# Reordering the last three tiles of a pipelined convolution and expert-FFN kernel, with a second transpose bank and the final store split over two DMA queues

A Trainium2 kernel in raw Bass, reviewed for correctness before it was run.

## The reference

~~~python
import numpy as np
import jax
import jax.numpy as jnp
def _softmax(x, axis=-1):
    return jax.nn.softmax(x, axis=axis)
def _gelu(x):
    return jax.nn.gelu(x, approximate=True)
def _silu(x):
    return jax.nn.silu(x)
def _sigmoid(x):
    return jax.nn.sigmoid(x)
def _layernorm(x, axis=-1, eps=1e-05):
    m = jnp.mean(x, axis=axis, keepdims=True)
    v = jnp.var(x, axis=axis, keepdims=True)
    return (x - m) / jnp.sqrt(v + eps)
def _scatter_add(tgt, idx, src, axis=0):
    return tgt.at[idx].add(src)
def _segment_sum(src, seg, n):
    return jax.ops.segment_sum(src, seg, n)
kernel_name = 'mk_adaln_ffn_d1_seqx_r8_29704f'
def setup_inputs(seed: int=0):
    np.random.seed(seed)
    _w = jnp.asarray
    def _rec_inputs():
        import jax
        import jax.numpy as jnp
        _rk = jax.random.key(seed)
        x = -0.000125 + 0.9999 * jax.random.normal(jax.random.fold_in(_rk, 1), (128, 32, 512), jnp.float32)
        _lenS = 32 - jax.random.randint(jax.random.fold_in(_rk, 7), (128,), 0, max(1, 32 // 4) + 1, jnp.int32)
        _lenS2 = 32 - jax.random.randint(jax.random.fold_in(_rk, 8), (128,), 0, max(1, 32 // 4) + 1, jnp.int32)
        cond_128 = 0.0061147 + 1.02565 * jax.random.normal(jax.random.fold_in(_rk, 11), (128, 128), jnp.float32)
        fside_S_0 = -0.022604 + 0.987366 * jax.random.normal(jax.random.fold_in(_rk, 12), (32,), jnp.float32)
        return (x, cond_128, fside_S_0)
    x, cond_128, fside_S_0 = _rec_inputs()
    def _L0_cond_setup():
        import jax, jax.numpy as jnp
        import numpy as np
        from jax import lax
        N, C_IN, L = (32, 32, 512)
        C_OUT, K, GROUPS = (32, 9, 4)
        C_DIM, PAD, STRIDE = (128, 4, 1)
        key = jax.random.key(seed)
        k1, k2, k3, k4, k5 = jax.random.split(key, 5)
        x = jax.random.normal(k1, (N, C_IN, L), dtype=jnp.float32)
        c = jax.random.normal(k2, (N, C_DIM), dtype=jnp.float32)
        weight = jax.random.normal(k3, (C_OUT, C_IN // GROUPS, K), dtype=jnp.float32)
        c_weight = jax.random.normal(k4, (C_OUT, C_DIM), dtype=jnp.float32)
        bias = jax.random.normal(k5, (C_OUT,), dtype=jnp.float32)
        return {'x': x, 'c': c, 'weight': weight, 'c_weight': c_weight, 'bias': bias}
    _L0_cond_all = _L0_cond_setup()
    _L0_cond_in = {k: v for k, v in _L0_cond_all.items() if k in ('weight', 'c_weight')}
    del _L0_cond_all
    def _L0_ffn_setup():
        import jax, jax.numpy as jnp
        import numpy as np
        SCALING = 32.0 / 16.0
        key = jax.random.key(seed)
        ks = jax.random.split(key, 7)
        B, T, D, O, R, E = (4, 256, 512, 512, 16, 8)
        x = jax.random.normal(ks[0], (B, T, D), dtype=jnp.float32)
        base_W = jax.random.normal(ks[1], (O, D), dtype=jnp.float32) * D ** (-0.5)
        base_b = jax.random.normal(ks[2], (O,), dtype=jnp.float32) * 0.01
        router_W = jax.random.normal(ks[3], (2 * E - 1, D), dtype=jnp.float32) * D ** (-0.5)
        router_b = jax.random.normal(ks[4], (2 * E - 1,), dtype=jnp.float32) * 0.01
        A = jax.random.normal(ks[5], (E, R, D), dtype=jnp.float32) * D ** (-0.5)
        Bm = jax.random.normal(ks[6], (E, O, R), dtype=jnp.float32) * R ** (-0.5)
        assigned_idx = 0
        others = [i for i in range(E) if i != assigned_idx]
        expert_map = jnp.array([assigned_idx] * E + others, dtype=jnp.int32)
        return {'x': x, 'base_W': base_W, 'base_b': base_b, 'router_W': router_W, 'router_b': router_b, 'A': A, 'B': Bm, 'expert_map': expert_map}
    _L0_ffn_all = _L0_ffn_setup()
    _L0_ffn_in = {k: v for k, v in _L0_ffn_all.items() if k in ('base_W', 'base_b', 'router_W', 'router_b', 'A', 'B', 'expert_map')}
    del _L0_ffn_all
    return {'x': x, 'cond_128': cond_128, 'fside_S_0': fside_S_0, 'L0_cond_weight': _L0_cond_in['weight'], 'L0_cond_c_weight': _L0_cond_in['c_weight'], 'L0_ffn_base_W': _L0_ffn_in['base_W'], 'L0_ffn_base_b': _L0_ffn_in['base_b'], 'L0_ffn_router_W': _L0_ffn_in['router_W'], 'L0_ffn_router_b': _L0_ffn_in['router_b'], 'L0_ffn_A': _L0_ffn_in['A'], 'L0_ffn_B': _L0_ffn_in['B'], 'L0_ffn_expert_map': _L0_ffn_in['expert_map']}
def reference(x, cond_128, fside_S_0, L0_cond_weight, L0_cond_c_weight, L0_ffn_base_W, L0_ffn_base_b, L0_ffn_router_W, L0_ffn_router_b, L0_ffn_A, L0_ffn_B, L0_ffn_expert_map):
    import jax
    import jax.numpy as jnp
    def _L0_cond_ref(x, c, weight, c_weight, bias):
        import jax, jax.numpy as jnp
        import numpy as np
        from jax import lax
        N, C_IN, L = (32, 32, 512)
        C_OUT, K, GROUPS = (32, 9, 4)
        C_DIM, PAD, STRIDE = (128, 4, 1)
        out = lax.conv_general_dilated(x, weight, window_strides=(STRIDE,), padding=[(PAD, PAD)], dimension_numbers=('NCH', 'OIH', 'NCH'), feature_group_count=GROUPS)
        ctx = jnp.einsum('nd,od->no', c, c_weight)
        out = out + ctx[:, :, None] + bias[None, :, None]
        return out
    def _L0_ffn_ref(x, base_W, base_b, router_W, router_b, A, B, expert_map):
        import jax, jax.numpy as jnp
        import numpy as np
        SCALING = 32.0 / 16.0
        E = A.shape[0]
        base_out = jnp.einsum('btd,od->bto', x, base_W) + base_b
        logits = jnp.einsum('btd,nd->btn', x, router_W) + router_b
        probs = jax.nn.softmax(logits, axis=-1)
        topk_p, topk_i = jax.lax.top_k(probs, E)
        mapped = expert_map[topk_i]
        onehot = (mapped[..., None] == jnp.arange(E)).astype(x.dtype)
        w = jnp.einsum('btk,btke->bte', topk_p, onehot)
        h = jnp.einsum('btd,erd->bter', x, A)
        lora = jnp.einsum('bter,eor->bto', h * w[..., None], B) * SCALING
        return base_out + lora
    x = x + _L0_ffn_ref(_L0_cond_ref(x, cond_128, L0_cond_weight, L0_cond_c_weight, fside_S_0), L0_ffn_base_W, L0_ffn_base_b, L0_ffn_router_W, L0_ffn_router_b, L0_ffn_A, L0_ffn_B, L0_ffn_expert_map)
    return x
_drawn_inputs = setup_inputs
def setup_inputs(seed=0):
    import zlib
    import numpy as np
    out = dict(_drawn_inputs(seed))
    spreads = {}
    factors = {'L0_ffn_base_b': 64.0, 'L0_ffn_router_b': 49.948}
    for name, (base, spread) in spreads.items():
        noise = np.random.default_rng([zlib.crc32(name.encode()), seed]).standard_normal(out[name].shape)
        drawn = base * np.exp(spread * noise) if base else spread * noise
        out[name] = jnp.asarray(drawn.astype(out[name].dtype))
    for name, factor in factors.items():
        out[name] = (out[name] * factor).astype(out[name].dtype)
    return out
~~~

## The kernel before

This version passed the check below.

~~~python
from contextlib import ExitStack
import concourse.bass as bass
from concourse import mybir
F32 = mybir.dt.float32
BF16 = mybir.dt.bfloat16
F32R = mybir.dt.float32r
I32 = mybir.dt.int32
ALU = mybir.AluOpType
ACT = mybir.ActivationFunctionType
AX_X = mybir.AxisListType.X
P = 128
N, C, L = 128, 32, 512
TAPS, GROUPS, PAD = 9, 4, 4
E, R = 8, 16
ROUTES = 2 * E - 1
TOP = E
LORA_SCALE = 32.0 / 16.0
LOWEST = -3.0e38
Q = P // C
TILES = N // Q
HALVES = 2
CH = C // HALVES
PAIR = 2 * Q
BP = P // CH
M = L // BP
MI = M + 1
BLOCKS = 2
MK = M // 2
TERMS = 3
START = 2
RUNS = BP // 2
HR = E * R
FRONT = HR + ROUTES + 1
WIDE = FRONT + L
BANK = 512
HALF = L // 2
XRING = 4
URING = 4
FIRST_UNIT = START * HALVES
UNROLL = 4
WARM_UP, WARM_BETWEEN, WARM_END = 9, 7, 4
def build(nc, x_start, x_even, x_odd, x_rows, conv_w, cond, wide_w, up_w, biases, expert_map, out):
    ctx = ExitStack()
    with ctx:
        def sb(name, shape, dt=F32):
            return ctx.enter_context(nc.sbuf_tensor(name, shape, dt))
        def pb(name, shape):
            return ctx.enter_context(nc.psum_tensor(name, shape, F32))
        def sem(name):
            return ctx.enter_context(nc.semaphore(name))
        conv_sb = sb("conv_sb", [P, HALVES, BLOCKS, P])
        conv_sum = sb("conv_sum", [P, HALVES, P])
        conv_hi = sb("conv_hi", [P, HALVES, BLOCKS + 1, P], F32R)
        conv_lo = sb("conv_lo", [P, HALVES, BLOCKS + 1, P], F32R)
        cond_in_sb = sb("cond_in_sb", [P, N + HALVES * P + HALVES])
        cond_t_sb = cond_in_sb[:, 0:N]
        cond_w_sb = cond_in_sb[:, N:N + HALVES * P].rearrange("p (h q) -> p h q", h=HALVES)
        conv_b_sb = cond_in_sb[:, N + HALVES * P:]
        cond_sb = sb("cond_sb", [P, HALVES, N])
        wide_sb = sb("wide_sb", [P, RUNS, WIDE])
        wide_hi = sb("wide_hi", [P, RUNS, WIDE], F32R)
        wide_lo = sb("wide_lo", [P, RUNS, WIDE], F32R)
        biases_sb = sb("biases_sb", [P, L + ROUTES])
        base_b_sb = biases_sb[:, 0:L]
        router_b_sb = biases_sb[:, L:]
        up_sb = sb("up_sb", [P, L])
        up_hi = sb("up_hi", [P, L], F32R)
        up_lo = sb("up_lo", [P, L], F32R)
        map_i = sb("map_i", [P, ROUTES], I32)
        map_f = sb("map_f", [P, ROUTES])
        is_expert = sb("is_expert", [P, E, ROUTES])
        ident = sb("ident", [P, P])
        zeros = sb("zeros", [P, L], BF16)
        zero_exp = sb("zero_exp", [P, 1])
        x_in = [sb(f"x_in{i}", [P, HALVES, PAIR, MI]) for i in range(START)]
        x_hi = [sb(f"x_hi{i}", [P, HALVES, PAIR, MI], F32R) for i in range(START)]
        x_lo = [sb(f"x_lo{i}", [P, HALVES, PAIR, MI], F32R) for i in range(START)]
        even = [sb(f"even{i}", [P, PAIR, MK + 1]) for i in range(URING)]
        terms = [sb(f"terms{i}", [P, TERMS, PAIR, MK]) for i in range(URING)]
        terms_hi = [sb(f"terms_hi{i}", [P, TERMS, PAIR, MK], F32R) for i in range(2)]
        terms_lo = [sb(f"terms_lo{i}", [P, TERMS, PAIR, MK], F32R) for i in range(2)]
        common = sb("common", [P, PAIR, MK])
        y_rows = [sb(f"y_rows{i}", [P, HALVES, PAIR, M]) for i in range(2)]
        xr = [sb(f"xr{i}", [P, L]) for i in range(XRING)]
        y = [sb(f"y{i}", [P, RUNS, P]) for i in range(2)]
        y_hi = [sb(f"y_hi{i}", [P, RUNS, P], F32R) for i in range(2)]
        y_lo = [sb(f"y_lo{i}", [P, RUNS, P], F32R) for i in range(2)]
        logits = [sb(f"logits{i}", [P, ROUTES]) for i in range(2)]
        minus_best = [sb(f"minus_best{i}", [P, 1]) for i in range(2)]
        top = [sb(f"top{i}", [P, TOP]) for i in range(2)]
        exps = [sb(f"exps{i}", [P, ROUTES]) for i in range(2)]
        total = [sb(f"total{i}", [P, 1]) for i in range(2)]
        inv = [sb(f"inv{i}", [P, 1]) for i in range(2)]
        spread = [sb(f"spread{i}", [P, E, ROUTES]) for i in range(2)]
        expert_w = [sb(f"expert_w{i}", [P, E]) for i in range(2)]
        hw = [sb(f"hw{i}", [P, E * R]) for i in range(2)]
        hw_hi = [sb(f"hw_hi{i}", [P, P], F32R) for i in range(2)]
        hw_lo = [sb(f"hw_lo{i}", [P, P], F32R) for i in range(2)]
        conv_banks = pb("conv_banks", [P, 2, BANK])
        conv_ps = conv_banks[:, :, :].rearrange("p h (n m) -> p h n m", m=M)
        own_ps = conv_banks[:, 0, :].rearrange("p (a n k) -> p a n k", a=2, k=MK)
        common_ps = conv_banks[:, 1, 0:PAIR * MK].rearrange("p (n k) -> p n k", k=MK)
        hwt_bank = pb("hwt_bank", [P, BANK])
        hwt_ps = hwt_bank[:, 0:P]
        odd_bank = pb("odd_bank", [P, BANK])
        odd_ps = odd_bank[:, 0:PAIR * MK].rearrange("p (n k) -> p n k", k=MK)
        wide_ps = [pb(f"wide_ps{i}", [P, 2, BANK]) for i in range(2)]
        first_ps = wide_ps[0][:, :, 0:Q * M].rearrange("p h (n m) -> p h n m", m=M)
        cond_ps = odd_bank[:, 0:HALVES * N].rearrange("p (h n) -> p h n", h=HALVES)
        conv_w_in = sem("conv_w_in")
        cond_in = sem("cond_in")
        wide_in = [sem(f"wide_in{i}") for i in range(RUNS // 2)]
        up_in = sem("up_in")
        biases_in = sem("biases_in")
        map_in = sem("map_in")
        zeros_ready = sem("zeros_ready")
        conv_hi_ready = sem("conv_hi_ready")
        conv_lo_ready = sem("conv_lo_ready")
        conv_summed = sem("conv_summed")
        conv_sum_hi_ready = sem("conv_sum_hi_ready")
        conv_sum_lo_ready = sem("conv_sum_lo_ready")
        x_first_in = sem("x_first_in")
        x_second_in = sem("x_second_in")
        x_third_in = sem("x_third_in")
        x_hi_first = sem("x_hi_first")
        x_hi_ready = sem("x_hi_ready")
        x_lo_first = sem("x_lo_first")
        first_done = sem("first_done")
        y_rows_first = sem("y_rows_first")
        cond_summed = sem("cond_summed")
        cond_biased = sem("cond_biased")
        wide_hi_ready = sem("wide_hi_ready")
        wide_lo_ready = sem("wide_lo_ready")
        up_hi_ready = sem("up_hi_ready")
        up_lo_ready = sem("up_lo_ready")
        map_ready = sem("map_ready")
        ident_zeroed = sem("ident_zeroed")
        ident_ready = sem("ident_ready")
        terms_loaded = [sem(f"terms_loaded{i}") for i in range(URING)]
        xr_loaded = [sem(f"xr_loaded{i}") for i in range(XRING)]
        stored = [sem(f"stored{i}") for i in range(XRING)]
        odd_ready = sem("odd_ready")
        differences_ready = sem("differences_ready")
        terms_hi_ready = sem("terms_hi_ready")
        terms_lo_ready = sem("terms_lo_ready")
        common_done = sem("common_done")
        common_ready = sem("common_ready")
        conv_done = sem("conv_done")
        y_rows_ready = sem("y_rows_ready")
        y_ready = sem("y_ready")
        y_hi_ready = sem("y_hi_ready")
        y_lo_ready = sem("y_lo_ready")
        front_done = sem("front_done")
        linear_done = sem("linear_done")
        logits_ready = sem("logits_ready")
        top_ready = sem("top_ready")
        best_ready = sem("best_ready")
        exps_ready = sem("exps_ready")
        inv_ready = sem("inv_ready")
        rest_ready = sem("rest_ready")
        weight_ready = sem("weight_ready")
        spread_ready = sem("spread_ready")
        expert_w_ready = sem("expert_w_ready")
        hw_ready = sem("hw_ready")
        hwt_done = sem("hwt_done")
        hw_hi_ready = sem("hw_hi_ready")
        hw_lo_ready = sem("hw_lo_ready")
        out_done = sem("out_done")
        xr_biased = sem("xr_biased")
        out_added = sem("out_added")
        def steps_of(eng, step):
            for t in range(UNROLL):
                step(t, t, t // 2)
            with eng.Fori(1, TILES // UNROLL - 2) as group:
                for k in range(UNROLL):
                    step(group * UNROLL + k, k, group * (UNROLL // 2) + k // 2)
            for t in range(TILES - 2 * UNROLL, TILES + 1):
                step(t, t % UNROLL, t // 2)
        def from_tile(t, least):
            return not isinstance(t, int) or t >= least
        def up_to_tile(t, most):
            return not isinstance(t, int) or t <= most
        def unit_of(k, p, ahead):
            pairs = (k % 2 + ahead) // 2
            return (k + ahead) % 2, p + pairs, (k // 2 + pairs) % 2
        def split_wide(eng, ops, runs):
            for r in runs:
                eng.wait_ge(wide_hi_ready, r + 1)
                ops.tensor_tensor(wide_lo[:, r, :], wide_sb[:, r, :],
                                  wide_hi[:, r, :].bitcast(F32), ALU.subtract)\
                    .then_inc(wide_lo_ready, 1)
        def sums_of(t, k):
            if isinstance(t, int) and t >= TILES - 2:
                return conv_banks[:, :, :] if t == TILES - 2 else wide_ps[0][:, :, :]
            return wide_ps[k % 2][:, :, :]
        def linear_sums(t, k):
            flat = sums_of(t, k).rearrange("p b n -> p (b n)")
            return flat[:, FRONT:FRONT + 2 * (BANK - FRONT)]\
                .rearrange("p (b n) -> p b n", b=2)[:, :, 0:HALF]
        def rest_of(t, k):
            return sums_of(t, k)[:, 0, FRONT + HALF:FRONT + HALF + ROUTES]
        def weight_of(t, k):
            return sums_of(t, k)[:, 0, FRONT + HALF + 2 * E:FRONT + HALF + 2 * E + ROUTES]
        block = ctx.enter_context(nc.Block())
        @block.sync
        def _(sync):
            sync.dma_start(x_in[0][:, :, 0:Q, :], x_start[0, :, :, 0:Q, :])\
                .then_inc(x_first_in, 16)
            sync.dma_start(cond_in_sb[:, :], cond).then_inc(cond_in, 16)
            sync.dma_start(x_in[0][:, :, Q:, :], x_start[0, :, :, Q:, :]).then_inc(x_second_in, 16)
            for r in range(0, RUNS, 2):
                sync.dma_start(wide_sb[:, r:r + 2, :], wide_w[:, r:r + 2, :])\
                    .then_inc(wide_in[r // 2], 16)
            sync.dma_start(x_in[1][:, :, :, :], x_start[1]).then_inc(x_third_in, 16)
            def load_terms(u, i):
                sync.dma_start(even[i][:, :, :], x_even[u]).then_inc(terms_loaded[i], 16)
                sync.dma_start(terms[i][:, TERMS - 1, :, :], x_odd[u])\
                    .then_inc(terms_loaded[i], 16)
            load_terms(0, 0)
            sync.dma_start(up_sb[:, :], up_w).then_inc(up_in, 16)
            load_terms(1, 1)
            sync.dma_start(xr[0][:, :], x_rows[0]).then_inc(xr_loaded[0], 16)
            load_terms(2, 2)
            sync.dma_start(xr[1][:, :], x_rows[1]).then_inc(xr_loaded[1], 16)
            load_terms(3, 3)
            def step(t, k, p):
                if from_tile(t, 2):
                    sync.wait_ge(out_added, t - 1)
                    sync.dma_start(out[t - 2], xr[(k - 2) % XRING][:, :])\
                        .then_inc(stored[(k - 2) % XRING], 16)
                if from_tile(t, 1) and up_to_tile(t, TILES - 2):
                    i = (k + 1) % XRING
                    if from_tile(t, 3):
                        sync.wait_ge(stored[i], (t - 3 - i) * 4 + 16)
                    sync.dma_start(xr[i][:, :], x_rows[t + 1]).then_inc(xr_loaded[i], 16)
                if up_to_tile(t, TILES - 9):
                    sync.wait_ge(terms_lo_ready, t + 1)
                    load_terms(t + 8 - FIRST_UNIT, k % URING)
            steps_of(sync, step)
            last = (TILES - 1) % XRING
            for b in range(2):
                columns = slice(b * HALF, (b + 1) * HALF)
                sync.wait_ge(out_added, TILES + b)
                sync.dma_start(out[TILES - 1, :, columns], xr[last][:, columns])\
                    .then_inc(stored[last], 16)
            for i in range(XRING):
                sync.wait_ge(stored[i], 16 * (TILES // XRING + (1 if i == last else 0)))
        @block.scalar
        def _(act):
            act.dma_start(conv_sb[:, :, :, :], conv_w).then_inc(conv_w_in, 16)
            act.wait_ge(zeros_ready, 1)
            nc.scalar.activation(zero_exp[:, :], zeros[:, 0:1], ACT.Exp)
            act.wait_ge(conv_w_in, 16)
            for h in range(HALVES):
                nc.scalar.activation(conv_hi[:, h, 0:BLOCKS, :], conv_sb[:, h, :, :], ACT.Copy)\
                    .then_inc(conv_hi_ready, 1)
            act.wait_ge(conv_summed, 1)
            nc.scalar.activation(conv_hi[:, :, BLOCKS, :], conv_sum[:, :, :], ACT.Copy)\
                .then_inc(conv_sum_hi_ready, 1)
            act.wait_ge(x_second_in, 16)
            nc.scalar.activation(x_hi[0][:, :, Q:, :], x_in[0][:, :, Q:, :], ACT.Copy)\
                .then_inc(x_hi_ready, 1)
            def wide_high(runs):
                for r in runs:
                    act.wait_ge(wide_in[r // 2], 16)
                    nc.scalar.activation(wide_hi[:, r, :], wide_sb[:, r, :], ACT.Copy)\
                        .then_inc(wide_hi_ready, 1)
            def exponentials(t, k):
                act.wait_ge(best_ready, t + 1)
                nc.scalar.activation(exps[k % 2][:, :], logits[k % 2][:, :], ACT.Exp,
                                     bias=minus_best[k % 2][:, 0:1],
                                     accum_out=total[k % 2][:, :]).then_inc(exps_ready, 1)
            def odd_up(u, i):
                act.wait_ge(terms_loaded[i], ((u - FIRST_UNIT - i) // URING + 1) * 32
                            if isinstance(u, int) else (u - FIRST_UNIT - i) * 8 + 32)
                if from_tile(u, FIRST_UNIT + 1):
                    act.wait_ge(differences_ready, u - FIRST_UNIT)
                nc.scalar.copy(odd_ps, terms[i][:, TERMS - 1, :, :]).then_inc(odd_ready, 1)
            def terms_high(u, i):
                act.wait_ge(differences_ready, u - FIRST_UNIT + 1)
                if from_tile(u, FIRST_UNIT + 2):
                    act.wait_ge(conv_done, u - 3)
                nc.scalar.activation(terms_hi[i % 2][:, :, :, :], terms[i][:, :, :, :], ACT.Copy)\
                    .then_inc(terms_hi_ready, 1)
            def y_high(t, k):
                act.wait_ge(y_ready, t + 1)
                if from_tile(t, 2):
                    act.wait_ge(linear_done, t - 1)
                nc.scalar.activation(y_hi[k % 2][:, :, :], y[k % 2][:, :, :], ACT.Copy)\
                    .then_inc(y_hi_ready, 1)
            def hw_high(t, k):
                if from_tile(t, 2):
                    act.wait_ge(out_done, t - 1)
                act.wait_ge(hwt_done, t + 1)
                nc.scalar.activation(hw_hi[k % 2][:, :], hwt_ps, ACT.Copy)\
                    .then_inc(hw_hi_ready, 1)
            wide_high(range(RUNS // 2))
            y_high(0, 0)
            wide_high(range(RUNS // 2, RUNS))
            act.wait_ge(x_third_in, 16)
            nc.scalar.activation(x_hi[1][:, :, :, :], x_in[1][:, :, :, :], ACT.Copy)\
                .then_inc(x_hi_ready, 1)
            y_high(1, 1)
            odd_up(FIRST_UNIT, 0)
            act.wait_ge(up_in, 16)
            nc.scalar.activation(up_hi[:, :], up_sb[:, :], ACT.Copy, scale=LORA_SCALE)\
                .then_inc(up_hi_ready, 1)
            terms_high(FIRST_UNIT, 0)
            odd_up(FIRST_UNIT + 1, 1)
            def step(t, k, p):
                if from_tile(t, 1) and up_to_tile(t, TILES - 2):
                    y_high(t + 1, k + 1)
                if from_tile(t, 1):
                    hw_high(t - 1, k - 1)
                if up_to_tile(t, TILES - 1):
                    exponentials(t, k)
                if up_to_tile(t, TILES - 6):
                    terms_high(t + 5, (k + 1) % URING)
                if up_to_tile(t, TILES - 7):
                    odd_up(t + 6, (k + 2) % URING)
            steps_of(act, step)
        @block.gpsimd
        def _(pool):
            nc.gpsimd.memset(zeros[:, :], 0.0).then_inc(zeros_ready, 1)
            nc.gpsimd.memset(ident[:, :], 0.0).then_inc(ident_zeroed, 1)
            pool.wait_ge(ident_zeroed, 1)
            nc.gpsimd.affine_select(out=ident[:, :], in_=ident[:, :], compare_op=ALU.not_equal,
                                    fill=1.0, base=0, pattern=[[-1, P]], channel_multiplier=1)\
                .then_inc(ident_ready, 1)
            pool.dma_start(map_i[:, :], expert_map.partition_broadcast(P)).then_inc(map_in, 16)
            pool.wait_ge(conv_w_in, 16)
            nc.gpsimd.tensor_tensor(conv_sum[:, :, :], conv_sb[:, :, 0, :], conv_sb[:, :, 1, :],
                                    ALU.add).then_inc(conv_summed, 1)
            pool.wait_ge(conv_sum_hi_ready, 1)
            nc.gpsimd.tensor_tensor(conv_lo[:, :, BLOCKS, :], conv_sum[:, :, :],
                                    conv_hi[:, :, BLOCKS, :].bitcast(F32), ALU.subtract)\
                .then_inc(conv_sum_lo_ready, 1)
            pool.dma_start(biases_sb[:, :], biases.partition_broadcast(P)).then_inc(biases_in, 16)
            def bias_rows(t, k):
                pool.wait_ge(xr_loaded[k], (t - k) * 4 + 16)
                nc.gpsimd.tensor_tensor(xr[k][:, :], xr[k][:, :], base_b_sb[:, :], ALU.add)\
                    .then_inc(xr_biased, 1)
            def terms_low(u, i):
                pool.wait_ge(terms_hi_ready, u - FIRST_UNIT + 1)
                nc.gpsimd.tensor_tensor(terms_lo[i % 2][:, :, :, :], terms[i][:, :, :, :],
                                        terms_hi[i % 2][:, :, :, :].bitcast(F32), ALU.subtract)\
                    .then_inc(terms_lo_ready, 1)
            def y_low(t, k):
                pool.wait_ge(y_hi_ready, t + 1)
                nc.gpsimd.tensor_tensor(y_lo[k % 2][:, :, :], y[k % 2][:, :, :],
                                        y_hi[k % 2][:, :, :].bitcast(F32), ALU.subtract)\
                    .then_inc(y_lo_ready, 1)
            split_wide(pool, nc.gpsimd, range(1))
            y_low(0, 0)
            pool.wait_ge(map_in, 16)
            nc.gpsimd.tensor_copy(map_f[:, :], map_i[:, :]).then_inc(map_ready, 1)
            pool.wait_ge(map_ready, 1)
            for e in range(E):
                nc.gpsimd.tensor_scalar(is_expert[:, e, :], map_f[:, :], float(e), None,
                                        ALU.is_equal).then_inc(map_ready, 1)
            y_low(1, 1)
            terms_low(FIRST_UNIT, 0)
            pool.wait_ge(biases_in, 16)
            def step(t, k, p):
                if up_to_tile(t, TILES - 1):
                    bias_rows(t, k)
                if from_tile(t, 1) and up_to_tile(t, TILES - 2):
                    y_low(t + 1, k + 1)
                if up_to_tile(t, TILES - 6):
                    terms_low(t + 5, (k + 1) % URING)
            steps_of(pool, step)
        @block.tensor
        def _(pe):
            def keep_warm(bank, count):
                for n in range(count):
                    nc.tensor.matmul(bank, zeros[:, 0:P], zeros[:, :], start=True, stop=True)
            def conv_first(sums, i, h, first, last):
                n = 0
                for w, a in ((conv_hi, x_hi), (conv_lo, x_hi), (conv_hi, x_lo)):
                    for b in range(BLOCKS):
                        mm = nc.tensor.matmul(sums, w[:, h, b, :],
                                              a[i][:, h, first:last, b:b + M], start=n == 0,
                                              stop=n == 3 * BLOCKS - 1)
                        n += 1
                return mm
            def conv_second_pair(h):
                pe.wait_ge(x_lo_first, h + 3)
                if h == 0:
                    pe.wait_ge(y_rows_first, 2 * HALVES)
                conv_first(conv_ps[:, h, :, :], 1, h, 0, PAIR).then_inc(conv_done, 1)
            def conv(t, k, p):
                i, h = k % 2, k % 2
                if not from_tile(t, 1):
                    pe.wait_ge(conv_sum_lo_ready, 1)
                pe.wait_ge(y_rows_ready, t + 2)
                pe.wait_ge(terms_lo_ready, t + 1)
                for j in (TERMS - 1, 0, 1):
                    sums = common_ps if j == TERMS - 1 else own_ps[:, j, :, :]
                    for w, a in ((conv_hi, terms_hi), (conv_lo, terms_hi), (conv_hi, terms_lo)):
                        mm = nc.tensor.matmul(sums, w[:, h, j, :], a[i][:, j, :, :],
                                              start=w is conv_hi and a is terms_hi,
                                              stop=a is terms_lo)
                    if j == TERMS - 1:
                        mm.then_inc(common_done, 1)
                mm.then_inc(conv_done, 1)
            FRONT_BANK, NEXT_BANK = 0, 1
            HIGH, W_REST, Y_REST = (y_hi, wide_hi), (y_hi, wide_lo), (y_lo, wide_hi)
            def linear(t, k, runs, banks=(FRONT_BANK, NEXT_BANK),
                       products=(HIGH, W_REST, Y_REST), last=(RUNS - 1, Y_REST)):
                for r in runs:
                    for product in products:
                        a, w = product
                        for b in banks:
                            columns = (0, FRONT + HALF) if b == FRONT_BANK else (FRONT + HALF, WIDE)
                            mm = nc.tensor.matmul(
                                sums_of(t, k)[:, b, 0:columns[1] - columns[0]], a[k % 2][:, r, :],
                                w[:, r, columns[0]:columns[1]],
                                start=r == 0 and product is HIGH,
                                stop=r == last[0] and product is last[1])
                return mm
            def turn_hw(t, k):
                if not from_tile(t, 1):
                    pe.wait_ge(ident_ready, 1)
                pe.wait_ge(hw_ready, t + 1)
                nc.tensor.transpose(hwt_ps, hw[k % 2][:, :], ident[:, :])\
                    .then_inc(hwt_done, 1)
            def up(t, k, groups=((FRONT_BANK, NEXT_BANK),)):
                if not from_tile(t, 1):
                    pe.wait_ge(up_lo_ready, 1)
                pe.wait_ge(hw_hi_ready, t + 1)
                for n, group in enumerate(groups):
                    for a, w in ((hw_hi, up_hi), (hw_hi, up_lo), (hw_lo, up_hi)):
                        if a is hw_lo and n == 0:
                            pe.wait_ge(hw_lo_ready, t + 1)
                        for b in group:
                            first = FRONT if b == FRONT_BANK else 0
                            mm = nc.tensor.matmul(
                                sums_of(t, k)[:, b, first:first + HALF], a[k % 2][:, :],
                                w[:, b * HALF:(b + 1) * HALF], start=False, stop=True,
                                skip_group_check=True)
                    mm.then_inc(out_done, 1)
            pe.wait_ge(zeros_ready, 1)
            keep_warm(wide_ps[1][:, 1, :], WARM_UP)
            for a in range(PAIR // Q):
                pe.wait_ge(x_lo_first, a + 1)
                for h in range(HALVES):
                    if a == 0:
                        pe.wait_ge(conv_lo_ready, h + 1)
                    sums = first_ps[:, h, :, :] if a == 0 else conv_ps[:, h, Q:, :]
                    mm = conv_first(sums, 0, h, a * Q, (a + 1) * Q)
                mm.then_inc(first_done, 1)
                if a == 0:
                    pe.wait_ge(cond_in, 16)
                    for h in range(HALVES):
                        mm = nc.tensor.matmul(cond_ps[:, h, :], cond_w_sb[:, h, :],
                                              cond_t_sb[:, :], start=True, stop=True)
                    mm.then_inc(cond_summed, 1)
            keep_warm(wide_ps[1][:, 1, :], WARM_BETWEEN)
            def first_step():
                runs = range(RUNS)
                pe.wait_ge(y_hi_ready, 1)
                for r in runs:
                    pe.wait_ge(wide_hi_ready, r + 1)
                    linear(0, 0, (r,), products=(HIGH,))
                pe.wait_ge(y_lo_ready, 1)
                linear(0, 0, runs, products=(Y_REST,), last=(RUNS - 1, W_REST))
                pe.wait_ge(wide_lo_ready, RUNS)
                for bank, done in ((FRONT_BANK, front_done), (NEXT_BANK, linear_done)):
                    linear(0, 0, runs, (bank,), (W_REST,), (RUNS - 1, W_REST)).then_inc(done, 1)
                conv_second_pair(0)
                conv_second_pair(1)
            def step(t, k, p):
                runs = range(RUNS)
                if isinstance(t, int) and t == TILES:
                    keep_warm(odd_bank[:, :], WARM_END)
                    turn_hw(t - 1, k - 1)
                    return up(t - 1, k - 1, ((FRONT_BANK,), (NEXT_BANK,)))
                if isinstance(t, int) and t == 0:
                    first_step()
                else:
                    pe.wait_ge(y_lo_ready, t + 1)
                    if from_tile(t, 2) and up_to_tile(t, TILES - 3):
                        pe.wait_ge(out_added, t - 1)
                    elif t == TILES - 2:
                        pe.wait_ge(y_rows_ready, TILES - 2)
                    linear(t, k, runs, (FRONT_BANK,)).then_inc(front_done, 1)
                    turn_hw(t - 1, k - 1)
                    linear(t, k, runs[:3], (NEXT_BANK,))
                    up(t - 1, k - 1)
                    linear(t, k, runs[3:], (NEXT_BANK,)).then_inc(linear_done, 1)
                if up_to_tile(t, TILES - 5):
                    conv(t, k, p)
            steps_of(pe, step)
        @block.vector
        def _(dve):
            def x_low_first(i, part):
                nc.vector.tensor_tensor(x_lo[i][part], x_in[i][part], x_hi[i][part].bitcast(F32),
                                        ALU.subtract).then_inc(x_lo_first, 1)
            def add_out(t, k):
                dve.wait_ge(xr_biased, t + 1)
                dve.wait_ge(out_done, t + 1)
                rows = xr[k][:, :].rearrange("p (b n) -> p b n", b=2)
                nc.vector.tensor_tensor(rows, linear_sums(t, k), rows, ALU.add)\
                    .then_inc(out_added, 1)
            def add_condition(rows, sums, c, ready):
                batches = c.shape[1]
                nc.vector.tensor_tensor(
                    rows.rearrange("p n (a k) -> p n k a", a=2),
                    sums.rearrange("p n (k a) -> p n k a", a=2),
                    c.unsqueeze(2).unsqueeze(3).to_broadcast([P, batches, MK, 2]), ALU.add)\
                    .then_inc(ready, 1)
            def condition(t, k, p):
                h, pair, i = unit_of(k, p, 3)
                dve.wait_ge(common_done, t)
                c = cond_sb[:, h, bass.ds(pair * PAIR, PAIR)]
                nc.vector.tensor_tensor(common[:, :, :], common_ps,
                                        c.unsqueeze(2).to_broadcast([P, PAIR, MK]), ALU.add)\
                    .then_inc(common_ready, 1)
                dve.wait_ge(conv_done, t + 2)
                dve.wait_ge(common_ready, t)
                nc.vector.tensor_tensor(
                    y_rows[i][:, h, :, :].rearrange("p n (a k) -> p a n k", a=2), own_ps,
                    common[:, :, :].unsqueeze(1).to_broadcast([P, 2, PAIR, MK]), ALU.add)\
                    .then_inc(y_rows_ready, 1)
            def difference(u, i):
                dve.wait_ge(odd_ready, u - FIRST_UNIT + 1)
                for j in range(2):
                    d = nc.vector.tensor_tensor(terms[i][:, j, :, :], even[i][:, :, j:j + MK],
                                                odd_ps, ALU.subtract)
                d.then_inc(differences_ready, 1)
            def choose(t, k):
                i = k % 2
                dve.wait_ge(front_done, t + 1)
                nc.vector.tensor_tensor(logits[i][:, :], sums_of(t, k)[:, 0, HR:HR + ROUTES],
                                        router_b_sb[:, :], ALU.add).then_inc(logits_ready, 1)
                dve.wait_ge(logits_ready, t + 1)
                nc.vector.tensor_reduce(minus_best[i][:, :], logits[i][:, :], AX_X, ALU.max,
                                        negate=True).then_inc(best_ready, 1)
                nc.vector.max(top[i][:, :], logits[i][:, :]).then_inc(top_ready, 1)
            def mark(t, k):
                i = k % 2
                if not from_tile(t, 1):
                    dve.wait_ge(top_ready, 1)
                nc.vector.match_replace(rest_of(t, k), top[i][:, :], logits[i][:, :], LOWEST)\
                    .then_inc(rest_ready, 1)
            def weigh(t, k):
                i = k % 2
                dve.wait_ge(exps_ready, t + 1)
                nc.vector.reciprocal(inv[i][:, :], total[i][:, :]).then_inc(inv_ready, 1)
                dve.wait_ge(rest_ready, t + 1)
                nc.vector.scalar_tensor_tensor(out=weight_of(t, k), in0=rest_of(t, k),
                                               scalar=LOWEST, in1=exps[i][:, :],
                                               op0=ALU.is_equal, op1=ALU.mult)\
                    .then_inc(weight_ready, 1)
                dve.wait_ge(weight_ready, t + 1)
                nc.vector.tensor_tensor(spread[i][:, :, :], is_expert[:, :, :],
                                        weight_of(t, k).unsqueeze(1).to_broadcast([P, E, ROUTES]),
                                        ALU.mult).then_inc(spread_ready, 1)
                dve.wait_ge(spread_ready, t + 1)
                nc.vector.tensor_reduce(expert_w[i][:, :], spread[i][:, :, :], AX_X, ALU.add)\
                    .then_inc(expert_w_ready, 1)
                if from_tile(t, 2):
                    dve.wait_ge(hwt_done, t - 1)
                dve.wait_ge(inv_ready, t + 1)
                dve.wait_ge(expert_w_ready, t + 1)
                nc.vector.scalar_tensor_tensor(
                    out=hw[i][:, :].rearrange("p (e r) -> p e r", e=E),
                    in0=sums_of(t, k)[:, 0, 0:HR].rearrange("p (e r) -> p e r", e=E),
                    scalar=inv[i][:, 0:1],
                    in1=expert_w[i][:, :].unsqueeze(2).to_broadcast([P, E, R]),
                    op0=ALU.mult, op1=ALU.mult).then_inc(hw_ready, 1)
            def turn(t, k):
                if isinstance(t, int) and t < 2:
                    dve.wait_ge(y_rows_first, HALVES * (t + 1))
                else:
                    dve.wait_ge(y_rows_ready, t - k % 2)
                if from_tile(t, 2):
                    dve.wait_ge(y_lo_ready, t - 1)
                own = slice(Q * (k % 2), Q * (k % 2) + Q)
                nc.vector.transpose(
                    y[k % 2][:, :, :].rearrange("p r (n h o) -> p h n r o", n=Q, h=HALVES),
                    y_rows[(k // 2) % 2][:, :, own, :]).then_inc(y_ready, 1)
            def hw_low(t, k):
                if up_to_tile(t, TILES - 2):
                    dve.wait_ge(top_ready, t + 2)
                dve.wait_ge(hw_hi_ready, t + 1)
                if from_tile(t, 2):
                    dve.wait_ge(out_done, t - 1)
                nc.vector.tensor_tensor(hw_lo[k % 2][:, :], hwt_ps,
                                        hw_hi[k % 2][:, :].bitcast(F32), ALU.subtract)\
                    .then_inc(hw_lo_ready, 1)
            every = slice(None)
            dve.wait_ge(x_first_in, 16)
            nc.vector.tensor_copy(x_hi[0][:, :, 0:Q, :], x_in[0][:, :, 0:Q, :])\
                .then_inc(x_hi_first, 1)
            dve.wait_ge(x_hi_first, 1)
            x_low_first(0, (every, every, slice(0, Q), every))
            for h in range(HALVES):
                dve.wait_ge(conv_hi_ready, h + 1)
                nc.vector.tensor_tensor(conv_lo[:, h, 0:BLOCKS, :], conv_sb[:, h, :, :],
                                        conv_hi[:, h, 0:BLOCKS, :].bitcast(F32), ALU.subtract)\
                    .then_inc(conv_lo_ready, 1)
            dve.wait_ge(x_hi_ready, 1)
            x_low_first(0, (every, every, slice(Q, PAIR), every))
            dve.wait_ge(cond_summed, 1)
            for h in range(HALVES):
                nc.vector.tensor_scalar(cond_sb[:, h, :], cond_ps[:, h, :], conv_b_sb[:, h:h + 1],
                                        None, ALU.add).then_inc(cond_biased, 1)
            dve.wait_ge(cond_biased, HALVES)
            for a, sums in ((0, first_ps), (1, conv_ps[:, :, Q:, :])):
                dve.wait_ge(first_done, a + 1)
                own = slice(a * Q, (a + 1) * Q)
                for h in range(HALVES):
                    add_condition(y_rows[0][:, h, own, :], sums[:, h, :, :], cond_sb[:, h, own],
                                  y_rows_first)
                turn(a, a)
            split_wide(dve, nc.vector, range(1, RUNS))
            dve.wait_ge(up_hi_ready, 1)
            nc.vector.scalar_tensor_tensor(out=up_lo[:, :], in0=up_sb[:, :], scalar=LORA_SCALE,
                                           in1=up_hi[:, :].bitcast(F32), op0=ALU.mult,
                                           op1=ALU.subtract).then_inc(up_lo_ready, 1)
            dve.wait_ge(x_hi_ready, 2)
            for h in range(HALVES):
                x_low_first(1, (every, h, every, every))
            difference(FIRST_UNIT, 0)
            for h in range(HALVES):
                dve.wait_ge(conv_done, h + 1)
                add_condition(y_rows[1][:, h, :, :], conv_ps[:, h, :, :],
                              cond_sb[:, h, PAIR:2 * PAIR], y_rows_ready)
            dve.wait_ge(biases_in, 16)
            def step(t, k, p):
                if from_tile(t, 1) and up_to_tile(t, TILES - 4):
                    condition(t, k, p)
                if up_to_tile(t, TILES - 3):
                    turn(t + 2, k + 2)
                if up_to_tile(t, TILES - 6):
                    difference(t + 5, (k + 1) % URING)
                if up_to_tile(t, TILES - 1):
                    choose(t, k)
                if from_tile(t, 1):
                    hw_low(t - 1, k - 1)
                if up_to_tile(t, TILES - 1):
                    if not from_tile(t, 1):
                        dve.wait_ge(map_ready, 1 + E)
                    mark(t, k)
                    weigh(t, k)
                if from_tile(t, 1) and up_to_tile(t, TILES - 1):
                    add_out(t - 1, (k - 1) % UNROLL)
            steps_of(dve, step)
            dve.wait_ge(xr_biased, TILES)
            for b in range(2):
                half = xr[(TILES - 1) % XRING][:, b * HALF:(b + 1) * HALF]
                dve.wait_ge(out_done, TILES + b)
                nc.vector.tensor_tensor(half, linear_sums(TILES - 1, 1)[:, b, :], half, ALU.add)\
                    .then_inc(out_added, 1)
def kernel(x, cond_128, fside_S_0, L0_cond_weight, L0_cond_c_weight, L0_ffn_base_W, L0_ffn_base_b,
           L0_ffn_router_W, L0_ffn_router_b, L0_ffn_A, L0_ffn_B, L0_ffn_expert_map):
    import numpy as np
    from concourse import bacc
    from concourse.bass_utils import run_bass_kernel_spmd
    x = np.asarray(x)
    per = C // GROUPS
    blocks = np.pad(x, ((0, 0), (0, 0), (PAD, BP - PAD)))
    blocks = blocks.reshape(N // PAIR, PAIR, HALVES, CH, MI, BP).transpose(0, 5, 3, 2, 1, 4)
    blocks = blocks.reshape(N // PAIR, P, HALVES, PAIR, MI)
    units = blocks[START:].transpose(0, 2, 1, 3, 4).reshape(-1, P, PAIR, MI)
    w = np.asarray(L0_cond_weight)
    conv = np.zeros((BP, CH, HALVES, BLOCKS, BP, CH), w.dtype)
    for b in range(BLOCKS):
        for s in range(BP):
            for r in range(BP):
                tap = BP * b + s - r
                if 0 <= tap < TAPS:
                    for g in range(GROUPS):
                        h, own = g * per // CH, slice(g * per % CH, g * per % CH + per)
                        conv[s, own, h, b, r, own] = w[g * per:(g + 1) * per, :, tap].T
    def by_output_row(a):
        a = np.asarray(a).reshape(HALVES, CH, -1)
        return np.stack([a] * BP).transpose(0, 2, 1, 3).reshape(P, HALVES, -1)
    def by_position(a):
        a = np.asarray(a).reshape(-1, MK, 2, BP // 2, 2)
        return a.transpose(3, 1, 2, 4, 0).reshape(P, RUNS, -1)
    columns = [by_position(L0_ffn_A), by_position(L0_ffn_router_W), by_position(L0_ffn_base_W)]
    columns[1] = np.pad(columns[1], ((0, 0), (0, 0), (0, FRONT - HR - ROUTES)))
    given = {
        "x_start": blocks[:START],
        "x_even": units[..., 0::2],
        "x_odd": units[..., 1::2],
        "x_rows": x.reshape(TILES, P, L),
        "conv_w": conv.reshape(P, HALVES, BLOCKS, P),
        "cond": np.concatenate([np.asarray(cond_128).T,
                                by_output_row(L0_cond_c_weight).transpose(2, 1, 0).reshape(P, -1),
                                by_output_row(fside_S_0).reshape(P, HALVES)], axis=1),
        "wide_w": np.concatenate(columns, axis=2),
        "up_w": np.asarray(L0_ffn_B).transpose(0, 2, 1).reshape(E * R, L),
        "biases": np.concatenate([L0_ffn_base_b, L0_ffn_router_b]),
        "expert_map": L0_ffn_expert_map,
    }
    nc = bacc.Bacc("TRN2", target_bir_lowering=False, num_devices=1)
    arrays, args = {}, []
    for name, a in given.items():
        a = np.ascontiguousarray(a)
        arrays[name] = a
        args.append(nc.dram_tensor(name, a.shape, mybir.dt.from_np(a.dtype),
                                   kind="ExternalInput").ap())
    out = nc.dram_tensor("out", (TILES, P, L), F32, kind="ExternalOutput").ap()
    build(nc, *args, out)
    r = run_bass_kernel_spmd(nc, [arrays], core_ids=[0])
    return r.results[0]["out"].reshape(N, C, L)
~~~

## The change

The change shortens the tail of the pipeline, where the last tiles would otherwise wait on each other in a chain. The front products of the last tile are issued while the tile before it is still in progress, so its routing runs early, and the last transposed activations go to `odd_bank`, which is free by then, instead of sharing `hwt_ps`. The scalar and vector engines take the last tile's softmax and weights ahead of the previous tile's splits. The two halves of the last output row block are stored from two queues, and the closing warm-up matmuls are dropped because real work fills the gap.

~~~diff
--- before.py
+++ after.py
@@ -37,9 +37,9 @@
 XRING = 4
 URING = 4
 FIRST_UNIT = START * HALVES
 UNROLL = 4
-WARM_UP, WARM_BETWEEN, WARM_END = 9, 7, 4
+WARM_UP, WARM_BETWEEN = 9, 7
 def build(nc, x_start, x_even, x_odd, x_rows, conv_w, cond, wide_w, up_w, biases, expert_map, out):
     ctx = ExitStack()
     with ctx:
         def sb(name, shape, dt=F32):
@@ -192,8 +192,10 @@
         def sums_of(t, k):
             if isinstance(t, int) and t >= TILES - 2:
                 return conv_banks[:, :, :] if t == TILES - 2 else wide_ps[0][:, :, :]
             return wide_ps[k % 2][:, :, :]
+        def hwt_of(t):
+            return odd_bank[:, 0:P] if isinstance(t, int) and t == TILES - 1 else hwt_ps
         def linear_sums(t, k):
             flat = sums_of(t, k).rearrange("p b n -> p (b n)")
             return flat[:, FRONT:FRONT + 2 * (BANK - FRONT)]\
                 .rearrange("p (b n) -> p b n", b=2)[:, :, 0:HALF]
@@ -237,13 +239,11 @@
                     sync.wait_ge(terms_lo_ready, t + 1)
                     load_terms(t + 8 - FIRST_UNIT, k % URING)
             steps_of(sync, step)
             last = (TILES - 1) % XRING
-            for b in range(2):
-                columns = slice(b * HALF, (b + 1) * HALF)
-                sync.wait_ge(out_added, TILES + b)
-                sync.dma_start(out[TILES - 1, :, columns], xr[last][:, columns])\
-                    .then_inc(stored[last], 16)
+            sync.wait_ge(out_added, TILES)
+            sync.dma_start(out[TILES - 1, :, 0:HALF], xr[last][:, 0:HALF])\
+                .then_inc(stored[last], 16)
             for i in range(XRING):
                 sync.wait_ge(stored[i], 16 * (TILES // XRING + (1 if i == last else 0)))
         @block.scalar
         def _(act):
@@ -291,9 +291,9 @@
             def hw_high(t, k):
                 if from_tile(t, 2):
                     act.wait_ge(out_done, t - 1)
                 act.wait_ge(hwt_done, t + 1)
-                nc.scalar.activation(hw_hi[k % 2][:, :], hwt_ps, ACT.Copy)\
+                nc.scalar.activation(hw_hi[k % 2][:, :], hwt_of(t), ACT.Copy)\
                     .then_inc(hw_hi_ready, 1)
             wide_high(range(RUNS // 2))
             y_high(0, 0)
             wide_high(range(RUNS // 2, RUNS))
@@ -309,8 +309,12 @@
             odd_up(FIRST_UNIT + 1, 1)
             def step(t, k, p):
                 if from_tile(t, 1) and up_to_tile(t, TILES - 2):
                     y_high(t + 1, k + 1)
+                if isinstance(t, int) and t == TILES - 1:
+                    exponentials(t, k)
+                    hw_high(t - 1, k - 1)
+                    return
                 if from_tile(t, 1):
                     hw_high(t - 1, k - 1)
                 if up_to_tile(t, TILES - 1):
                     exponentials(t, k)
@@ -318,8 +322,11 @@
                     terms_high(t + 5, (k + 1) % URING)
                 if up_to_tile(t, TILES - 7):
                     odd_up(t + 6, (k + 2) % URING)
             steps_of(act, step)
+            last = (TILES - 1) % XRING
+            act.wait_ge(out_added, TILES + 1)
+            act.dma_start(out[TILES - 1, :, HALF:], xr[last][:, HALF:]).then_inc(stored[last], 16)
         @block.gpsimd
         def _(pool):
             nc.gpsimd.memset(zeros[:, :], 0.0).then_inc(zeros_ready, 1)
             nc.gpsimd.memset(ident[:, :], 0.0).then_inc(ident_zeroed, 1)
@@ -421,9 +428,9 @@
             def turn_hw(t, k):
                 if not from_tile(t, 1):
                     pe.wait_ge(ident_ready, 1)
                 pe.wait_ge(hw_ready, t + 1)
-                nc.tensor.transpose(hwt_ps, hw[k % 2][:, :], ident[:, :])\
+                nc.tensor.transpose(hwt_of(t), hw[k % 2][:, :], ident[:, :])\
                     .then_inc(hwt_done, 1)
             def up(t, k, groups=((FRONT_BANK, NEXT_BANK),)):
                 if not from_tile(t, 1):
                     pe.wait_ge(up_lo_ready, 1)
@@ -468,22 +475,37 @@
                 for bank, done in ((FRONT_BANK, front_done), (NEXT_BANK, linear_done)):
                     linear(0, 0, runs, (bank,), (W_REST,), (RUNS - 1, W_REST)).then_inc(done, 1)
                 conv_second_pair(0)
                 conv_second_pair(1)
+            def last_steps(t, k):
+                if t == TILES - 2:
+                    pe.wait_ge(y_lo_ready, t + 1)
+                    pe.wait_ge(y_rows_ready, TILES - 2)
+                    linear(t, k, range(RUNS), (FRONT_BANK,)).then_inc(front_done, 1)
+                    turn_hw(t - 1, k - 1)
+                    linear(t, k, range(2), (NEXT_BANK,))
+                    pe.wait_ge(y_lo_ready, t + 2)
+                    pe.wait_ge(out_added, t - 1)
+                    linear(t + 1, k + 1, range(RUNS), (FRONT_BANK,)).then_inc(front_done, 1)
+                    up(t - 1, k - 1)
+                    linear(t, k, range(2, RUNS), (NEXT_BANK,)).then_inc(linear_done, 1)
+                elif t == TILES - 1:
+                    turn_hw(t - 1, k - 1)
+                    linear(t, k, range(RUNS), (NEXT_BANK,)).then_inc(linear_done, 1)
+                    turn_hw(t, k)
+                    up(t - 1, k - 1)
+                else:
+                    up(t - 1, k - 1, ((FRONT_BANK,), (NEXT_BANK,)))
             def step(t, k, p):
                 runs = range(RUNS)
-                if isinstance(t, int) and t == TILES:
-                    keep_warm(odd_bank[:, :], WARM_END)
-                    turn_hw(t - 1, k - 1)
-                    return up(t - 1, k - 1, ((FRONT_BANK,), (NEXT_BANK,)))
+                if isinstance(t, int) and t >= TILES - 2:
+                    return last_steps(t, k)
                 if isinstance(t, int) and t == 0:
                     first_step()
                 else:
                     pe.wait_ge(y_lo_ready, t + 1)
-                    if from_tile(t, 2) and up_to_tile(t, TILES - 3):
+                    if from_tile(t, 2):
                         pe.wait_ge(out_added, t - 1)
-                    elif t == TILES - 2:
-                        pe.wait_ge(y_rows_ready, TILES - 2)
                     linear(t, k, runs, (FRONT_BANK,)).then_inc(front_done, 1)
                     turn_hw(t - 1, k - 1)
                     linear(t, k, runs[:3], (NEXT_BANK,))
                     up(t - 1, k - 1)
@@ -585,9 +607,9 @@
                     dve.wait_ge(top_ready, t + 2)
                 dve.wait_ge(hw_hi_ready, t + 1)
                 if from_tile(t, 2):
                     dve.wait_ge(out_done, t - 1)
-                nc.vector.tensor_tensor(hw_lo[k % 2][:, :], hwt_ps,
+                nc.vector.tensor_tensor(hw_lo[k % 2][:, :], hwt_of(t),
                                         hw_hi[k % 2][:, :].bitcast(F32), ALU.subtract)\
                     .then_inc(hw_lo_ready, 1)
             every = slice(None)
             dve.wait_ge(x_first_in, 16)
@@ -636,18 +658,26 @@
                 if up_to_tile(t, TILES - 6):
                     difference(t + 5, (k + 1) % URING)
                 if up_to_tile(t, TILES - 1):
                     choose(t, k)
+                if isinstance(t, int) and t == TILES - 1:
+                    add_out(t - 2, (k - 2) % UNROLL)
+                    dve.wait_ge(top_ready, t + 1)
+                    mark(t, k)
+                    weigh(t, k)
+                    hw_low(t - 1, k - 1)
+                    return
                 if from_tile(t, 1):
                     hw_low(t - 1, k - 1)
                 if up_to_tile(t, TILES - 1):
                     if not from_tile(t, 1):
                         dve.wait_ge(map_ready, 1 + E)
                     mark(t, k)
                     weigh(t, k)
-                if from_tile(t, 1) and up_to_tile(t, TILES - 1):
+                if from_tile(t, 1) and up_to_tile(t, TILES - 3):
                     add_out(t - 1, (k - 1) % UNROLL)
             steps_of(dve, step)
+            add_out(TILES - 2, (TILES - 2) % UNROLL)
             dve.wait_ge(xr_biased, TILES)
             for b in range(2):
                 half = xr[(TILES - 1) % XRING][:, b * HALF:(b + 1) * HALF]
                 dve.wait_ge(out_done, TILES + b)
~~~

## The check

The check is the build for the chip, then a run in the instruction-level simulator with its race detector on. The run must end, and the outputs must be finite and agree with the reference within bounds. The ways it can end:

A. it passes
B. a data race: two accesses to the same memory (SBUF, PSUM or DRAM) that nothing orders, a PSUM bank conflict among them
C. a semaphore race: a wait that different increments can meet, or an increment or clear that is not ordered with a wait and can change what the wait sees
D. deadlock or hang: instructions wait on each other for ever, whether the build finds the cycle, the simulator stops, or the run times out
E. NaN or inf turns up in an output or on the way
F. wrong values: finite, but they differ from the reference by more than the check allows
G. a read of memory that was never written or still holds another tile's data, or an access out of bounds
H. the build refuses the kernel: no space, an operand or instruction that the hardware rules do not allow, or a check of the builder such as low-precision accumulation
I. the chip stops the program with an error

## The review, before the run

With `TILES` = 32, only steps 30 to 32 and the code after `steps_of` change in effect. In steps 2 to 29 the PE wait `out_added, t - 1` is the same as before.

**PE order.**
- Step 30: front(30), turn(29), next(30, runs 0-1), front(31), up(29), next(30, runs 2-3).
- Step 31: turn(30), next(31), turn(31), up(30).
- Step 32: up(31) in two groups.

**Sum banks.**
- Tile 31 writes `wide_ps[0]`, last read by `add_out(28)`. `pe.wait_ge(out_added, t - 1)` at t = 30 asks for 29, and `add_out(28)` in DVE step 29 is the 29th increment.
- Tile 30 writes `conv_banks`. `y_rows_ready` reaches 2 + 28 = 30, which equals `TILES - 2`.
- Tile 29 stays in `wide_ps[1]`, which is not written again after up(29). Moving `add_out(29)` to DVE step 31 is therefore harmless.
- next(30) is an open accumulation group while front(31) starts. The Trainium skill's PSUM page says a starting matmul clears the bits of its own bank only. The banks here are `conv_banks` bank 1 and `wide_ps[0]` bank 0.
- `mark(31)` and `weigh(31)` use bank 0 of `wide_ps[0]` while PE writes bank 1. up(31) returns to bank 0 only after `hw_hi_ready` 32, which follows `hw_ready` 32.

**Transpose banks.** This is the place that deserves the least trust.
- turn(30) overwrites `hwt_ps` after up(29) has waited for `hw_hi_ready` and `hw_lo_ready` 30, so both readers of tile 29 are done.
- turn(31) runs before up(30), so `hwt_ps` may still be in use. `hwt_of(31)` selects `odd_bank` in all three users: `turn_hw`, `hw_high` and `hw_low`.
- The last earlier use of `odd_bank` is `difference(31)` in DVE step 26. It is ordered through `terms_hi_ready` to `terms_lo_ready` 28, which conv(27) waits for.
- DVE reads a tile's transpose only after that tile's `hw_hi_ready`, so ACT and DVE do not collide over one tile's transpose.

**Cycles.**
- front(31) needs `y_lo_ready` 32. That comes from Pool step 30, after ACT `y_high(31)`, which needs `linear_done` 30 from PE step 29.
- Pool's `bias_rows(30)` needs the load issued in sync step 29, which needs `out_added` 28.
- `choose(31)` needs `front_done` 32. `add_out(29)` needs `out_done` 30, and up(29) gets `hw_lo_ready` 30 from DVE step 30.
- `weigh(31)` needs `exps_ready` 32. ACT runs `exponentials(31)` before `hw_high(30)`, so it does not wait on a later PE step.
- turn(31) needs `hw_ready` 32, issued before `hw_low(30)`. up(30) then gets `hw_lo_ready` 31. `hw_low(31)` and `hw_high(31)` follow in step 32. No cycle remains.

**Buffer reuse.**
- `hw[1]` is rewritten by `weigh(31)` after `hwt_done` 30.
- `hw_hi[0]` and `hw_lo[0]` wait for `out_done` 29; index 1 waits for 30.
- `logits[1]`, `exps[1]` and `total[1]` are ordered by `exps_ready` 30 and then `best_ready` 32.
- `mark(31)` no longer follows `hw_low(30)`, which supplied its wait on `top`. The explicit `dve.wait_ge(top_ready, t + 1)` replaces it.

**Output counts.** `out_added` rises in tile order: 29, 30, 31, then 32 and 33 for the halves. Sync waits for 30, 31 and 32; ACT waits for 33. `xr` indices 1, 2 and 3 match tiles 29, 30 and 31.

`stored[3]` gets seven earlier stores plus two halves, 9 × 16 = 144, exactly the final wait. Two queues raise it, but 144 is the whole total, so no partial mix can satisfy it. The earlier wait of 112 precedes ACT's store through load 31, `xr_biased` 32 and the final add. The halves are disjoint in SBUF and DRAM.

**Shapes and numerics.** `odd_bank[:, 0:P]` is [128, 128] fp32 like `hwt_ps`. In step 32, `k - 1` is -1 and `% 2` gives 1, the right buffer. Products and splits are unchanged, and each PSUM chain keeps its first matmul with `start`. `WARM_END` has no remaining use. ACT already issues a DMA for `conv_w`.

Chances: A 92%, B 3%, C 1.5%, D 1.5%, E 0.3%, F 0.7%, G 0.4%, H 0.5%, I 0.1%.

Forecast: A

## The result

The version passed the check. It also gave the right result on a Trainium2 chip.

## An earlier try

An earlier version of this change failed with a data race:

~~~text
PsumBankConflict: PSUM bank conflict (core 0): PE WRITE(hwt_bank) and the earlier DVE READ(hwt_bank) both use PSUM bank 2, partitions 0-31, and nothing orders them: the earlier instruction is DVE instruction #512 and engine PE is only synchronized with DVE instructions through #511. Two engines may not access one 2048-byte PSUM bank within the same 32-partition quadrant at the same time, reads included and whether or not their bytes overlap (here partitions 0-127 on DVE and 0-127 on PE): the bank is one single-ported RAM per partition and the hardware does not arbitrate. On trn2 the NEFF runs to completion and NRT reports TRAINIUM_NC_ERROR_TYPE_PSUM_COLLISION (NRT_EXEC_COMPLETED_WITH_ERR, code 1004), a colliding read can return corrupted data and a colliding Activation or DVE write is mostly dropped; measured for every pairing of a PE write, an Activation read or write and a DVE read or write in one block, clean across quadrants and across banks. Order the two with a semaphore wait, or put them on different banks. (neuron-cc's scheduler fences such pairs, in a pass concourse does not run; Tile serializes the accesses to each PSUM bank.)
[cut]
~~~

From that version to this one:

~~~diff
--- before.py
+++ after.py
@@ -193,6 +193,8 @@
             if isinstance(t, int) and t >= TILES - 2:
                 return conv_banks[:, :, :] if t == TILES - 2 else wide_ps[0][:, :, :]
             return wide_ps[k % 2][:, :, :]
+        def hwt_of(t):
+            return odd_bank[:, 0:P] if isinstance(t, int) and t == TILES - 1 else hwt_ps
         def linear_sums(t, k):
             flat = sums_of(t, k).rearrange("p b n -> p (b n)")
             return flat[:, FRONT:FRONT + 2 * (BANK - FRONT)]\
@@ -290,7 +292,7 @@
                 if from_tile(t, 2):
                     act.wait_ge(out_done, t - 1)
                 act.wait_ge(hwt_done, t + 1)
-                nc.scalar.activation(hw_hi[k % 2][:, :], hwt_ps, ACT.Copy)\
+                nc.scalar.activation(hw_hi[k % 2][:, :], hwt_of(t), ACT.Copy)\
                     .then_inc(hw_hi_ready, 1)
             wide_high(range(RUNS // 2))
             y_high(0, 0)
@@ -308,6 +310,10 @@
             def step(t, k, p):
                 if from_tile(t, 1) and up_to_tile(t, TILES - 2):
                     y_high(t + 1, k + 1)
+                if isinstance(t, int) and t == TILES - 1:
+                    exponentials(t, k)
+                    hw_high(t - 1, k - 1)
+                    return
                 if from_tile(t, 1):
                     hw_high(t - 1, k - 1)
                 if up_to_tile(t, TILES - 1):
@@ -423,7 +429,7 @@
                 if not from_tile(t, 1):
                     pe.wait_ge(ident_ready, 1)
                 pe.wait_ge(hw_ready, t + 1)
-                nc.tensor.transpose(hwt_ps, hw[k % 2][:, :], ident[:, :])\
+                nc.tensor.transpose(hwt_of(t), hw[k % 2][:, :], ident[:, :])\
                     .then_inc(hwt_done, 1)
             def up(t, k, groups=((FRONT_BANK, NEXT_BANK),)):
                 if not from_tile(t, 1):
@@ -602,7 +608,7 @@
                 dve.wait_ge(hw_hi_ready, t + 1)
                 if from_tile(t, 2):
                     dve.wait_ge(out_done, t - 1)
-                nc.vector.tensor_tensor(hw_lo[k % 2][:, :], hwt_ps,
+                nc.vector.tensor_tensor(hw_lo[k % 2][:, :], hwt_of(t),
                                         hw_hi[k % 2][:, :].bitcast(F32), ALU.subtract)\
                     .then_inc(hw_lo_ready, 1)
             every = slice(None)
~~~

## Which parts matter

Each of these was run through the same check:

- the change without its part at lines 241 to 295 (from `for b in range(2):`) of the kernel before: failed with a data race ("PsumBankConflict: PSUM bank conflict (core 0): Activation READ(hwt_bank) and the earlier DVE READ(hwt_bank) both use PSUM bank 2, partitions 0-31, and nothing orders them: the earlier instruction is DVE instruction #512 and engine Activation is only synchronized with DVE instructions through #511. Two engines may not access one 2048-byte PSUM bank within the same 32-partition quadrant at the same time, reads included and whether or not their bytes overlap (here partitions 0-127 on DVE and 0-127 on Activation): the bank is one single-ported RAM per partit")
- the change without its part at lines 313 to 322 (from `if from_tile(t, 1):`) of the kernel before: deadlocked ("DeadlockException: Deadlock detected! / simulate(): machine quiescent with 5 timeline(s) still parked — deadlock: /   core 0 I-2075: parked on SemWait { wait: SyncWait { sync_type: semaphore, id: 141, ant_name: Some("stored3"), wait_mode: sem_ge_imm, wait_value: Some(144), wait_reg: None }, receive_overhead_ns: 0 }")

## Why

**Tile 31's transpose.** In `last_steps`, step 31 issues `turn_hw(t, k)` before `up(t - 1, k - 1)`. In DVE step 31, `weigh(31)` raises `hw_ready` to 32, and only then does `hw_low(t - 1, k - 1)` read tile 30's transpose from `hwt_ps`. PE's wait `hw_ready, t + 1` therefore orders turn(31) after `weigh(31)` but not after `hw_low(30)`. The wait that would cover that read, `hw_lo_ready, t + 1` inside up(30), comes later in PE order.

`hwt_of` closes the gap by giving tile 31 `odd_bank`. The earlier try lacked it and failed on exactly this pair: a PE write of `hwt_bank` against a DVE read of it, with PE synchronised only one DVE instruction short.

**All three users must agree.** The run without lines 241 to 295 put `hwt_ps` back into `hw_high`, and sync's store of both halves back into its queue, and failed with "Activation READ(hwt_bank)" against "DVE READ(hwt_bank)". `hw_high(31)` waits for `hwt_done` 32. That chains through turn(31) to `hw_ready` 32 and again stops short of `hw_low(30)`. Two unordered reads of one bank in the same 32-partition quadrant are enough. The value would also have been tile 30's transpose, but the detector stopped the run first.

**`odd_bank` is free.** Its last earlier reader is `difference(31)` in DVE step 26. `terms_high(31)` waits for `differences_ready` 28, `terms_low(31)` follows, and conv(27) waits for `terms_lo_ready` 28. PE has passed all of that before step 31.

**`hwt_ps` for tile 30.** turn(30) opens PE step 31. up(29), in PE step 30, has already waited for `hw_hi_ready` and `hw_lo_ready` 30, so both readers of tile 29 are done.

**Sum banks.** front(31) overwrites `wide_ps[0]` after `pe.wait_ge(out_added, t - 1)`, which is 29 at t = 30. `add_out(28)` in DVE step 29 is the 29th increment. A smaller value there would let PE overwrite sums not yet added (not run). `add_out(29)` moves to DVE step 31, which is harmless because nothing writes `wide_ps[1]` after up(29).

**The split store.** `stored[3]` receives seven whole stores and two halves, 9 × 16 = 144, which is the last value sync waits for. Sync issues the first half after `out_added` 32. ACT issues the second after `act.wait_ge(out_added, TILES + 1)`, 33.

The run without lines 313 to 322 drops ACT's store along with ACT's early exit. Sync's final wait stands after its own half store and had at most 128 to see. No remaining instruction held the missing 16. The tool shows that wait: `stored3`, value 144.

**ACT order in step 31.** That same run put `hw_high(30)` back ahead of `exponentials(31)`. The one wait its message shows is the store count, which sync reaches only after `out_added` 32, and no bank conflict was reported. The code agrees: `hw_high(30)` needs `hwt_done` 31 from turn(30), which needs `hw_ready` 31 from DVE step 30, before anything that uses `exponentials(31)`. The new order looks like a latency choice.

**Not settled.** No run removed `dve.wait_ge(top_ready, t + 1)` or changed the `out_added` and `y_rows_ready` values in `last_steps`. The passing run shows them to be enough for the simulator; that each is needed is not shown. The run with the old ACT order never reached a comparison of outputs.

## On a chip

The simulator pass leaves open how two DMA queues and real engine timing interleave; this version also gave the right result on a Trainium2 chip, which the result above states. The Trainium skill's DMA page says transfers from SP and ACT interleave on the same engines with no order between them, so a wait for less than the full total of 144 could pass with part of a half store still in flight. Whether dropping the closing warm-up matmuls costs or gains time is shown by nothing here.

## The review in hindsight

The forecast was right. The deciding step was "turn(31) runs before up(30), so `hwt_ps` may still be in use", followed by checking that `hwt_of` stands in `turn_hw`, `hw_high` and `hw_low`. Both the earlier try and the run without lines 241 to 295 fail at exactly that place, so it was also rightly named as the least trusted.

The count of 9 × 16 = 144 is borne out by the run that lost ACT's store.

One sentence is right but can be read for more than it says: "ACT runs `exponentials(31)` before `hw_high(30)`, so it does not wait on a later PE step." It stands in the list of cycles, but the order prevents none. turn(30) is the first instruction of PE step 31 and its one semaphore wait is `hw_ready` 31 from DVE step 30; nothing in PE step 30 needs `exponentials(31)`, so the old order closes no cycle either.

## What to carry to other kernels

When a producer is moved ahead of the consumer step whose waits used to protect a shared PSUM bank, list every reader of the bank and find the wait that now covers the last one; a semaphore raised one instruction before that read does not. If the data moves to another bank, change the writer and every reader together, since two engines reading the same quadrant of one bank with nothing to order them is already a conflict. When a store is split over queues, recount the final wait against every increment, because one missing half leaves it waiting for ever.
